# A change to a kernel

A Trainium2 kernel in raw Bass. Each change is traced through the code before it is run; then its result is given, and at the end why.

## The inputs

The reference program's inputs, by name, type and shape:

~~~text
L0_attn_x: float32 [1, 4096, 256]
L0_attn_in_ln_w: float32 [256]
L0_attn_in_ln_b: float32 [256]
L0_attn_q_ln_w: float32 [256]
L0_attn_q_ln_b: float32 [256]
L0_attn_k_ln_w: float32 [256]
L0_attn_k_ln_b: float32 [256]
L0_attn_out_ln_w: float32 [256]
L0_attn_out_ln_b: float32 [256]
L0_attn_W_in: float32 [256, 1024]
L0_attn_W_out: float32 [512, 256]
L0_attn_Wq: float32 [256, 512]
L0_attn_bq: float32 [512]
L0_attn_Wk: float32 [256, 512]
L0_attn_bk: float32 [512]
L0_attn_smear_factor: float32 [16]
L0_attn_log_scale: float32 [16]
L0_ffn_wqkv: float32 [2, 256, 1536]
L0_ffn_q_scale: float32 [2, 64]
L0_ffn_k_scale: float32 [2, 64]
L0_ffn_wo: float32 [2, 512, 256]
L0_ffn_ln_g: float32 [2, 256]
L0_ffn_ln_b: float32 [2, 256]
L0_ffn_w1: float32 [2, 256, 1364]
L0_ffn_b1: float32 [2, 1364]
L0_ffn_w2: float32 [2, 682, 256]
L0_ffn_b2: float32 [2, 256]
~~~

## The kernel

This version passes the check below. Parts that the changes do not touch are left out, as marked.

~~~python
from contextlib import ExitStack
import numpy as np
import concourse.bass as bass
from concourse import mybir
F32 = mybir.dt.float32
F32R = mybir.dt.float32r
ALU = mybir.AluOpType
ACT = mybir.ActivationFunctionType
AX_X = mybir.AxisListType.X
P = 128
D = 256
DC = D // P
TOKENS = 4096
NW = TOKENS // P
# ... lines 15 to 18 left out
MH, MD = 16, 32
ME = MH * MD
MG = ME // P
MR = P // MD
MV = MD + 1
# ... lines 24 to 54 left out
    before = np.where(i >= j, f(0), f(MASKED)).astype(f)
# ... lines 56 to 62 left out
    at, n = {}, 0
    for name, a in parts.items():
        at[name] = (n, n + a.shape[1])
# ... lines 66 to 79 left out
        self.k, self.c, self.low = k, c, low
# ... lines 81 to 83 left out
    def back(self, d):
        return Unit(self.k, self.c - d, self.low - d)
# ... lines 86 to 89 left out
class Steps:
    def __init__(self, sem, names):
        self.sem, self.names, self.next = sem, names.split(), 0
    def done(self, name):
        assert self.names[self.next] == name, (self.names[self.next], name)
        self.next = (self.next + 1) % len(self.names)
        return self.sem
    def at(self, name, unit):
        return len(self.names) * unit.number() + self.names.index(name) + 1
def build(nc, x_d, in_w, in_b, q_w, q_b, k_w, k_b, out_w, out_b, W_in, W_out, Wq, bq, Wk, bk,
# ... lines 100 to 106 left out
    with ExitStack() as ctx:
# ... lines 108 to 113 left out
        def sem(name):
            return ctx.enter_context(nc.semaphore(name))
# ... lines 116 to 130 left out
        wout_s = sb("wout_s", [P, ME // P, D])
        wqkv_s, wqkv_in = sb_halves("wqkv_s", [P, 2, DC, 3 * E])
        wo_s, wo_in = sb_halves("wo_s", [P, 2, E // P, D])
        w1_s = sb("w1_s", [P, DC, 2 * HIDP])
        w2_s = sb("w2_s", [P, HC, D])
        b1_s = [sb(f"b1_s{l}", [P, 2 * HC]) for l in range(LAYERS)]
        b2_s = sb("b2_s", [P, D])
        rot_scale = [sb(f"rot_scale{l}", [P, 4, 2, HD // 2]) for l in range(LAYERS)]
        bias_mix = sb("bias_mix", [P, 4, ME])
        out_w_s = sb("out_w_s", [P, D])
        out_b_s = sb("out_b_s", [P, D])
# ... lines 142 to 149 left out
        x_s = sb("x_s", [P, 2, D])
        xn = sb("xn", [P, 2, D])
        xh = sb("xh", [P, D])
# ... lines 153 to 158 left out
        p_lin = mix_work[:, 2 * ME:3 * ME]
        p_tanh = mix_work[:, 3 * ME:4 * ME]
        att = mix_work[:, :].rearrange("p (r g i) -> p r g i", r=MR, g=MG)
        gate = sb("gate", [P, ME])
# ... lines 163 to 166 left out
        v_mix = sb("v_mix", [P, MH, MV])
# ... lines 168 to 174 left out
        state = sb("state", [P, MG, MR * MV])
        o_den = sb("o_den", [P, 2, 2 * MR])
        o_rec = sb("o_rec", [P, 2, 2 * MR])
        stats_y = sb("stats_y", [P, 6])
        mv_y = sb("mv_y", [P, 2])
        small_y = sb("small_y", [P, 2])
        y_n = sb("y_n", [P, D])
        s_out = sb("s_out", [P, D])
# ... lines 183 to 202 left out
        x1 = sb("x1", [P, 2, D])
        x1_shift = sb("x1_shift", [P, 2, P])
        x1b = sb("x1b", [P, 2, D])
# ... lines 206 to 208 left out
        h_n = sb("h_n", [P, D])
# ... lines 210 to 213 left out
        x2 = sb("x2", [P, D])
        s_in = s_out
        x_in = y_n
        y_tanh = gel[:, 0:2, :].rearrange("p a b -> p (a b)")
        y_out = gate[:, 0:D]
        bank = [ctx.enter_context(nc.psum_tensor(f"bank{i}", [P, 512], F32)) for i in range(8)]
        mix_bank = bank[0:2]
        proj_bank = bank[2]
        att_bank = bank[3:6]
# ... lines 223 to 232 stand in the diff
        proj_act = Steps(sem("proj_act"), "halo xt q k square v qt kt")
        proj_dve = Steps(sem("proj_dve"), "xl sqsum clip cos rot knorm ql kl")
        proj_pool = Steps(sem("proj_pool"), "table other inv")
        att_pe = Steps(sem("att_pe"), "sa0 sa1 sb0 sb1 ta0 ta1 pva tb0 tb1 pvb wo")
        att_act = Steps(sem("att_act"), "ea0 ea1 eb0 ta0 ta1 eb1 pva tb0 tb1 pvb")
        att_dve = Steps(sem("att_dve"), "sa0 ma0 sa1 ma1 sb0 mb0 ra0 na0 ra1 na1 rb0 nb0 sb1 mb1 "
                        "rb1 nb1 la lb x1")
        att_pool = Steps(sem("att_pool"), "x1b")
        mlp_pe = Steps(sem("mlp_pe"), "ht g0 a0 ga w2")
        mlp_act = Steps(sem("mlp_act"), "ht g0 ga")
        mlp_dve = Steps(sem("mlp_dve"), "stat aggr var hn a0 ga x2")
        mlp_pool = Steps(sem("mlp_pool"), "rstd")
        fin_act = Steps(sem("fin_act"), "tanh")
        fin_dve = Steps(sem("fin_dve"), "u us out")
# ... lines 247 to 264 left out
        setup_pe = Steps(sem("setup_pe"), "cols vp q k b1_0 b1_1")
        setup_act = Steps(sem("setup_act"), "scale smear mix_h qkv_0 wo_0 qkv_1 wo_1")
        setup_dve = Steps(sem("setup_dve"), "cols spread bias rneg rcopy smear1 smear2 keep eps half mix_l "
# ... lines 268 to 274 left out
        QKV_CUT = {0: 0, NW: 1}
        WO_CUT = {1: 0, NW + 1: 1}
        W1_FOLD = {1: 0, NW + 2: 1}
# ... lines 278 to 281 left out
        window = lambda u: u if u.low < NW else u.back(NW)
        layer = lambda u: 0 if u.low < NW else 1
        def halved(ap):
            return ap.bitcast(F32R)
        def iterations(eng, body):
            edge = 4
            for first, last in ((0, NW), (NW, UNITS)):
# ... lines 289 to 298 left out
        def turn_bank(u, a):
            return proj_bank if u.low < NW else mix_bank[a]
        def norm_cols(n):
            return cols[:, n * DC:(n + 1) * DC]
        def streams(i):
            return (i if i.low < NW else None,
# ... lines 305 to 307 left out
                    i.back(3) if i.low >= NW + 3 else None)
        @block.sync
        def _(sp):
# ... lines 311 to 330 left out
            sp.dma_start(bias_mix[:, 2, :], everywhere(bq)).then_inc(small_loaded, 16)
            sp.dma_start(bias_mix[:, 3, :], everywhere(bk)).then_inc(small_loaded, 16)
# ... lines 333 to 335 left out
            for r in range(MR):
                sp.dma_start(smear_s[r * MD:(r + 1) * MD, :],
                             smear.rearrange("(g r) -> r g", r=MR)[r:r + 1, :].to_broadcast([MD, MG]),
# ... lines 339 to 343 left out
            def load_wqkv(l):
                sp.dma_start(wqkv_in[:, 1, :, :], wqkv[l].rearrange("(c p) n -> p c n", p=P)).then_inc(wqkv_loaded, 16)
# ... lines 346 to 360 left out
            load_wqkv(0)
# ... lines 362 to 365 left out
            def body(i):
                mix, proj, att_u, mlp_u, fin = streams(i)
                if i.low + 1 < NW:
# ... lines 369 to 373 left out
                elif i.low + 1 < UNITS and i.low + 1 >= NW:
# ... lines 375 to 377 left out
                    if n.low >= NW + 2:
                        sp.wait_ge(proj_pe.sem, proj_pe.at("xt", n.back(2)))
# ... lines 380 to 389 left out
                if proj is not None and layer(proj) == 1:
                    rows = row(window(proj))
                    sp.wait_ge(att_dve.sem, att_dve.at("x1", proj.back(2)))
                    sp.dma_start(x_res[:, proj.parity, :], x2_d[rows, :]).then_inc(res_loaded[proj.parity], 16)
# ... lines 394 to 398 left out
                if mlp_u is not None and layer(mlp_u) == 1:
                    w = window(mlp_u)
                    rows = row(w)
                    if w.low == 0:
                        sp.wait_ge(s_stored, 16 * NW)
                    sp.dma_start(s_in[:, :], s_d[rows, :]).then_inc(s_loaded, 16)
                    sp.dma_start(x_in[:, :], x_f[rows, :]).then_inc(xin_loaded, 16)
                if att_u is not None:
                    a, p = att_u, att_u.parity
                    sp.wait_ge(att_dve.sem, att_dve.at("x1", a))
                    sp.dma_start(x1_shift[1:P, p, :], x1[0:P - 1, p, P:D]).then_inc(shifted[p], 16)
                    if a.back(1).exists():
                        sp.wait_ge(mlp_dve.sem, mlp_dve.at("hn", a.back(1)))
                    if a.low + 1 < UNITS:
                        last = zero_row if a.low == NW - 1 else x1[P - 1:P, p, P:D]
                        sp.dma_start(x1_shift[0:1, 1 - p, :], last).then_inc(shifted[1 - p], 16)
                if mlp_u is not None and mlp_u.low == NW - 1:
                    sp.wait_ge(mlp_pe.sem, mlp_pe.at("ga", mlp_u))
                    load_w1(1)
                if mlp_u is not None and layer(mlp_u) == 0:
                    rows = row(mlp_u)
                    sp.wait_ge(mlp_dve.sem, mlp_dve.at("x2", mlp_u))
                    sp.dma_start(x2_d[rows, :], x2[:, :]).then_inc(x2_stored, 16)
                if mix is not None:
                    rows = row(mix)
                    sp.wait_ge(mix_pool.sem, mix_pool.at("s", mix))
                    sp.dma_start(s_d[rows, :], s_out[:, :]).then_inc(s_stored, 16)
                if proj is not None and proj.low == NW - 1:
                    sp.wait_ge(proj_pe.sem, proj_pe.at("v", proj))
                    load_wqkv(1)
                if att_u is not None and att_u.low == NW - 1:
                    sp.wait_ge(att_pe.sem, att_pe.at("wo", att_u))
                    load_wo(1)
                    sp.wait_ge(att_pool.sem, att_pool.at("x1b", att_u))
                    load_b2(1)
                if mlp_u is not None and mlp_u.low == NW - 1:
                    sp.wait_ge(mlp_pe.sem, mlp_pe.at("w2", mlp_u))
                    load_w2(1)
            iterations(sp, body)
            sp.wait_ge(out_stored, 16 * NW)
            sp.wait_ge(s_stored, 16 * NW)
            sp.wait_ge(x2_stored, 16 * NW)
        @block.gpsimd
        def _(pool):
# ... lines 443 to 449 left out
            pool.memset(v_mix[:, :, MD:MV], 1.0).then_inc(setup_pool, 1)
# ... lines 451 to 454 left out
            def body(i):
                mix, proj, att_u, mlp_u, fin = streams(i)
# ... lines 457 to 462 left out
                if proj is not None:
                    u, p = proj, proj.parity
# ... lines 465 to 470 left out
                    pool.tensor_tensor(rot_t[:, :, :, :],
                                       rot_s[:, p, :, :].unsqueeze(2).to_broadcast([P, 4, 2, HD // 2]),
                                       rot_scale[layer(u)][:, :, :, :], ALU.mult).then_inc(proj_pool.done("table"), 1)
                if proj is not None:
                    u = proj
# ... lines 476 to 479 left out
                    for a in range(2):
                        for s in range(2):
                            ins = pool.tensor_tensor(o5[:, a, :, s, :], r5[:, a, :, 1 - s, :],
                                                     rot_t[:, 2 + a, s, :].unsqueeze(1).to_broadcast([P, H, HD // 2]),
                                                     ALU.mult)
                    ins.then_inc(proj_pool.done("other"), 1)
                if mix is not None:
                    n = mix
                    pool.wait_ge(mix_dve.sem, mix_dve.at("max", n))
                    qk_h = qk.rearrange("p (h d) -> p h d", d=MD)
                    pool.tensor_tensor(qk_h, qk_h, qk_max[:, :].unsqueeze(2).to_broadcast([P, 2 * MH, MD]),
                                       ALU.subtract).then_inc(mix_pool.done("sub"), 1)
                if proj is not None:
                    u, p = proj, proj.parity
                    pool.wait_ge(proj_dve.sem, proj_dve.at("clip", u))
                    root(inv_norm[:, p, :], sq_clip[:, :], 2 * H).then_inc(proj_pool.done("inv"), 1)
                if mix is not None:
                    n = mix
                    pool.wait_ge(mix_dve.sem, mix_dve.at("kinv", n))
                    k_h = qk[:, ME:2 * ME].rearrange("p (h d) -> p h d", d=MD)
                    pool.tensor_tensor(k_h, k_h, k_norm[:, :].unsqueeze(2).to_broadcast([P, MH, MD]),
                                       ALU.mult).then_inc(mix_pool.done("kn"), 1)
                    pool.wait_ge(mix_act.sem, mix_act.at("kt", n))
                    pool.tensor_tensor(kT_mix[:, :, :], kT_raw[:, :, 1:P + 1],
                                       keep_s[:, :].unsqueeze(2).to_broadcast([P, MG, P]),
                                       ALU.mult).then_inc(mix_pool.done("kkeep"), 1)
# ... lines 506 to 511 stand in the diff
                    if window(att_u).low == 0:
                        pool.wait_ge(b2_loaded, 16 * (layer(att_u) + 1))
                    pool.wait_ge(att_dve.sem, att_dve.at("x1", att_u))
                    pool.tensor_tensor(x1b[:, att_u.parity, :], x1[:, att_u.parity, :], b2_s[:, :],
                                       ALU.add).then_inc(att_pool.done("x1b"), 1)
                if i.low + 1 < NW:
                    norm2(i.back(-1))
                if mix is not None:
                    pool.wait_ge(mix_pe.sem, mix_pe.at("o1", mix))
                    pool.tensor_tensor(state[:, :, :], state[:, :, :],
                                       whole_decay.unsqueeze(2).to_broadcast([P, MG, MR * MV]),
                                       ALU.mult).then_inc(mix_pool.done("sdec"), 1)
                if mix is not None:
# ... lines 525 to 531 stand in the diff
                        pool.wait_ge(s_stored, 16 * n.number())
                    pool.wait_ge(mix_pool.sem, mix_pool.at("yw", n))
                    pool.tensor_tensor(s_out[:, :], y_n[:, :], out_b_s[:, :], ALU.add)\
                        .then_inc(mix_pool.done("s"), 1)
            def norm1(n):
# ... lines 537 to 543 left out
        def _(act):
# ... lines 545 to 575 left out
            def body(i):
                mix, proj, a, m, f = streams(i)
                if i.low in QKV_CUT:
                    cut_qkv(QKV_CUT[i.low])
                if proj is not None:
                    act.wait_ge(proj_pe.sem, proj_pe.at("xt", proj))
                    if proj.back(1).exists():
                        act.wait_ge(proj_dve.sem, proj_dve.at("xl", proj.back(1)))
                    if window(proj).low > 0:
# ... lines 585 to 588 left out
                    act.wait_ge(proj_act.sem, proj_act.at("halo", proj))
                    copy(halved(xT[:, 0, :, 1:P + 1]), proj_bank[:, 0:D].rearrange("p (c t) -> p c t", c=DC))\
                        .then_inc(proj_act.done("xt"), 1)
                if mix is not None:
                    act.wait_ge(mix_pe.sem, mix_pe.at("xt", mix))
                    copy(halved(xhT[:, 0, :, :]), mix_bank[0][:, 0:D].rearrange("p (c t) -> p c t", c=DC))\
                        .then_inc(mix_act.done("xt"), 1)
                if f is not None:
                    act.wait_ge(mlp_dve.sem, mlp_dve.at("x2", f))
                    act.activation(y_tanh, x2[:, :], ACT.Tanh, scale=0.5).then_inc(fin_act.done("tanh"), 1)
                if a is not None:
                    exps("a0", a)
                if proj is not None:
                    act.wait_ge(proj_pe.sem, proj_pe.at("q", proj))
# ... lines 603 to 606 left out
                if proj is not None:
                    act.wait_ge(proj_pe.sem, proj_pe.at("k", proj))
                    copy(raw[:, E:2 * E], proj_bank[:, :]).then_inc(proj_act.done("k"), 1)
                if m is not None:
                    act.wait_ge(mlp_pe.sem, mlp_pe.at("ht", m))
                    copy(hT_n[:, :, :], mlp_bank[1][:, 0:D].rearrange("p (c t) -> p c t", c=DC))\
                        .then_inc(mlp_act.done("ht"), 1)
                if proj is not None:
                    act.wait_ge(proj_act.sem, proj_act.at("k", proj))
# ... lines 616 to 619 left out
                if mix is not None:
                    act.wait_ge(mix_pool.sem, mix_pool.at("sub", mix))
                    act.activation(qk, qk, ACT.Exp).then_inc(mix_act.done("exp"), 1)
                if a is not None:
                    exps("b1", a)
                if mix is not None:
                    act.wait_ge(mix_dve.sem, mix_dve.at("p", mix))
                    act.activation(p_tanh, p_lin, ACT.Tanh, scale=0.5).then_inc(mix_act.done("tanh"), 1)
# ... lines 628 to 642 left out
                if mix is not None:
                    act.wait_ge(mix_pe.sem, mix_pe.at("kt", mix))
                    if mix.low > 0:
                        copy(kT_raw[:, :, 0:1], kT_raw[:, :, P:P + 1]).then_inc(mix_act.done("halo"), 1)
                    else:
                        copy(kT_raw[:, :, 0:1], zero_col[:, :].unsqueeze(1).to_broadcast([P, MG, 1]))\
                            .then_inc(mix_act.done("halo"), 1)
                    act.wait_ge(mix_act.sem, mix_act.at("halo", mix))
                    copy(kT_raw[:, :, 1:P + 1], mix_bank[0][:, :].rearrange("p (g i) -> p g i", g=MG))\
                        .then_inc(mix_act.done("kt"), 1)
                if mix is not None:
                    act.wait_ge(mix_pe.sem, mix_pe.at("qt", mix))
                    copy(qT_mix[:, :, :], mix_bank[1][:, :].rearrange("p (g i) -> p g i", g=MG))\
                        .then_inc(mix_act.done("qt"), 1)
# ... lines 657 to 666 left out
                if a is not None:
                    act.wait_ge(att_pe.sem, att_pe.at("pvb", a))
                    copy(halved(oT[:, 0, 2:4, :]), att_bank[0][:, 0:2 * P].rearrange("p (b i) -> p b i", b=2))\
                        .then_inc(att_act.done("pvb"), 1)
                if proj is not None:
                    act.wait_ge(proj_pe.sem, proj_pe.at("v", proj))
                    if a is not None:
                        act.wait_ge(att_pe.sem, att_pe.at("pvb", a))
                    copy(v_loc[:, proj.parity, :], proj_bank[:, :]).then_inc(proj_act.done("v"), 1)
                if proj is not None:
                    act.wait_ge(proj_pe.sem, proj_pe.at("qt", proj))
                    copy(halved(qT[:, 0, :, :]), turn_bank(proj, 0)[:, :].rearrange("p (g i) -> p g i", g=HP))\
                        .then_inc(proj_act.done("qt"), 1)
                if proj is not None:
                    act.wait_ge(proj_pe.sem, proj_pe.at("kt", proj))
# ... lines 682 to 686 left out
                if mix is not None:
                    act.wait_ge(mix_pe.sem, mix_pe.at("gt", mix))
                    copy(goT, mix_bank[0][:, :].rearrange("p (g i) -> p g i", g=MG))\
                        .then_inc(mix_act.done("gt"), 1)
            iterations(act, body)
        @block.vector
        def _(dve):
# ... lines 694 to 713 left out
            def norm2(n):
# ... lines 715 to 718 left out
                dve.tensor_scalar(xn[:, p, :], x_s[:, p, :], mv_x[:, 0:1], small_x[:, 1:2],
                                  ALU.subtract, ALU.mult).then_inc(norm_dve.done("xn"), 1)
                dve.tensor_scalar(small_x[:, 2:3], mv_x[:, 1:2], small_x[:, 1:2], small_x[:, 1:2],
                                  ALU.mult, ALU.mult).then_inc(norm_dve.done("sq"), 1)
# ... lines 723 to 725 left out
            def norm3(n):
                p = n.parity
                dve.wait_ge(norm_pool.sem, norm_pool.at("rstd2", n))
                if n.back(1).exists():
                    dve.wait_ge(mix_pe.sem, mix_pe.at("xt", n.back(1)))
                dve.tensor_scalar(xh[:, :], xn[:, p, :], small_x[:, 3:4], None, ALU.mult)\
                   .then_inc(norm_dve.done("xh"), 1)
            def scores(step, a, b):
# ... lines 734 to 745 left out
                dve.tensor_scalar(neg_max[:, 2 * s:2 * s + 2], row_max[:, 2 * s:2 * s + 2], -QK_SCALE, None,
                                  ALU.mult).then_inc(att_dve.done("m" + step), 1)
# ... lines 748 to 757 left out
            def heads(ap):
                return ap.rearrange("p (h d) -> p h d", d=MD)
            def mix_read(mix, g):
# ... lines 761 to 764 left out
                dve.wait_ge(mix_pe.sem, mix_pe.at("o" + k, mix))
                dve.scalar_tensor_tensor(den, b[:, :, MD], 2.0, q_eps[:, g * MR:(g + 2) * MR],
                                         ALU.mult, ALU.add).then_inc(mix_dve.done("den" + k), 1)
# ... lines 768 to 776 left out
            def state_add(mix, g):
                k = str(g // 2)
                b = mix_bank[g // 2][:, 0:2 * MR * MV].rearrange("p (g c) -> p g c", g=2)
                dve.wait_ge(mix_pe.sem, mix_pe.at("st" + k, mix))
                dve.wait_ge(mix_pool.sem, mix_pool.at("sdec", mix))
                for r in range(MR):
                    rows, cols = slice(r * MD, (r + 1) * MD), slice(r * MV, (r + 1) * MV)
                    ins = dve.tensor_tensor(state[rows, g:g + 2, cols], b[rows, :, cols],
                                            state[rows, g:g + 2, cols], ALU.add)
                ins.then_inc(mix_dve.done("st" + k), 1)
            def decay_scores(mix, r):
                b = mix_bank[r % 2][:, :].rearrange("p (g i) -> p g i", g=MG)
                dve.wait_ge(mix_pe.sem, mix_pe.at(f"s{r}", mix))
                dve.tensor_tensor(att[:, r, 0:MG // 2, :], b[:, 0:MG // 2, :], decay[:, r, :, :], ALU.mult)
                dve.tensor_tensor(att[:, r, MG // 2:MG, :], b[:, MG // 2:MG, :],
                                  causal.unsqueeze(1).to_broadcast([P, MG // 2, P]), ALU.mult)\
                   .then_inc(mix_dve.done(f"s{r}"), 1)
            def hidden_tail(m):
                bias = b1_s[layer(m)]
                dve.wait_ge(mlp_act.sem, mlp_act.at("ga", m))
                for j in range(4, HC):
                    ins = dve.scalar_tensor_tensor(hid[:, j, :], mlp_bank[0][:, (j - 2) * P:(j - 1) * P],
                                                   bias[:, j:j + 1], gel[:, j, :], ALU.add, ALU.mult)
# ... lines 800 to 806 left out
            dve.tensor_copy(bias_mix[:, 0, :], bank[0][:, :])
            dve.tensor_copy(bias_mix[:, 1, :], bank[1][:, :])
            dve.wait_ge(setup_pe.sem, setup_pe.at("k", ONCE))
            dve.tensor_tensor(bias_mix[:, 2, :], bank[2][:, :], bias_mix[:, 2, :], ALU.add)
            dve.tensor_tensor(bias_mix[:, 3, :], bank[3][:, :], bias_mix[:, 3, :], ALU.add)\
               .then_inc(setup_dve.done("bias"), 1)
            for l in range(LAYERS):
                ins = dve.tensor_scalar(rot_scale[l][:, 2:4, 0, :], rot_scale[l][:, 0:2, 1, :], -1.0, None, ALU.mult)
# ... lines 815 to 819 left out
            dve.tensor_scalar(smear_s[:, :], smear_s[:, :], 1.0, None, ALU.add).then_inc(setup_dve.done("smear1"), 1)
# ... lines 821 to 823 left out
            dve.tensor_scalar(keep_s[:, :], smear_s[:, :], -1.0, 1.0, ALU.mult, ALU.add)\
               .then_inc(setup_dve.done("keep"), 1)
            dve.tensor_scalar(head_eps[:, :], head_scale[:, :], 2 * EPS, None, ALU.mult)\
               .then_inc(setup_dve.done("eps"), 1)
            dve.tensor_scalar(out_w_s[:, :], out_w_s[:, :], 0.5, None, ALU.mult)
            dve.tensor_scalar(out_b_s[:, :], out_b_s[:, :], 0.5, None, ALU.mult)\
# ... lines 830 to 832 left out
            def low(w, w_in, c, scale):
                return dve.scalar_tensor_tensor(halved(w[:, 1, c, :]), w_in[:, 1, c, :], norm_cols(scale)[:, c:c + 1],
                                                w[:, 0, c, :], ALU.mult, ALU.subtract)
# ... lines 836 to 840 left out
            def cut_qkv(l):
                dve.wait_ge(setup_act.sem, setup_act.at(f"qkv_{l}", ONCE))
                dve.tensor_tensor(halved(wqkv_s[:, 1, :, :]), wqkv_in[:, 1, :, :], wqkv_s[:, 0, :, :], ALU.subtract)\
                   .then_inc(setup_dve.done(f"qkv_{l}"), 1)
            def cut_wo(l):
                dve.wait_ge(setup_act.sem, setup_act.at(f"wo_{l}", ONCE))
                dve.tensor_tensor(halved(wo_s[:, 1, :, :]), wo_in[:, 1, :, :], wo_s[:, 0, :, :], ALU.subtract)\
                   .then_inc(setup_dve.done(f"wo_{l}"), 1)
            def low_out(a, first, name, steps):
                dve.wait_ge(att_act.sem, att_act.at(name, a))
                dve.tensor_tensor(halved(oT[:, 1, first:first + 2, :]),
                                  att_bank[0][:, 0:2 * P].rearrange("p (b i) -> p b i", b=2),
                                  oT[:, 0, first:first + 2, :], ALU.subtract).then_inc(att_dve.done(steps), 1)
            def low_turned(u, name, done, halves, b):
                dve.wait_ge(proj_act.sem, proj_act.at(name, u))
                dve.tensor_tensor(halved(halves[:, 1]), b[:, :].rearrange("p (g i) -> p g i", g=HP), halves[:, 0],
                                  ALU.subtract).then_inc(proj_dve.done(done), 1)
            def low_x(xt, b):
                return dve.tensor_tensor(halved(xt[:, 1, :, :]), b[:, 0:D].rearrange("p (c t) -> p c t", c=DC),
                                         xt[:, 0, :, :], ALU.subtract)
            def fold(l):
                at = NORM_ROWS + l * 2 * HC
                dve.wait_ge(setup_pe.sem, setup_pe.at(f"b1_{l}", ONCE))
                dve.tensor_tensor(b1_s[l][:, :], proj_bank[:, 0:2 * HC], cols[:, at:at + 2 * HC], ALU.add)\
                   .then_inc(setup_dve.done(f"b1_{l}"), 1)
                for c in range(DC):
                    ins = dve.tensor_scalar(w1_s[:, c, :], w1_s[:, c, :], norm_cols(6 + 2 * l)[:, c:c + 1],
                                            None, ALU.mult)
                ins.then_inc(setup_dve.done(f"w1_{l}"), 1)
            def body(i):
                mix, u, a, m, f = streams(i)
                nxt = i.back(-1) if i.low + 1 < NW else None
                if i.low in QKV_CUT:
                    cut_qkv(QKV_CUT[i.low])
                if i.low in W1_FOLD:
                    fold(W1_FOLD[i.low])
                if u is not None:
                    dve.wait_ge(proj_act.sem, proj_act.at("xt", u))
                    low_x(xT[:, :, :, 1:P + 1], proj_bank).then_inc(proj_dve.done("xl"), 1)
# ... lines 880 to 885 stand in the diff
                    dve.wait_ge(shifted[m.parity], 32 * (m.turn() + 1))
                    dve.bn_stats(stats_h[:, 0:6], x1[:, m.parity, 0:P])
                    dve.bn_stats(stats_h[:, 6:12], x1_shift[:, m.parity, :]).then_inc(mlp_dve.done("stat"), 1)
                    dve.wait_ge(mlp_dve.sem, mlp_dve.at("stat", m))
                    pace()
                    dve.bn_aggr(mv_h[:, :], stats_h[:, :]).then_inc(mlp_dve.done("aggr"), 1)
                    dve.wait_ge(mlp_dve.sem, mlp_dve.at("aggr", m))
                    dve.tensor_scalar(small_h[:, 0:1], mv_h[:, 1:2], EPS, None, ALU.add)\
# ... lines 894 to 896 left out
                if m is not None:
                    dve.wait_ge(mlp_pool.sem, mlp_pool.at("rstd", m))
                    dve.tensor_scalar(h_n[:, 0:P], x1[:, m.parity, 0:P], mv_h[:, 0:1], small_h[:, 1:2],
                                      ALU.subtract, ALU.mult)
                    dve.tensor_scalar(h_n[:, P:D], x1_shift[:, m.parity, :], mv_h[:, 0:1], small_h[:, 1:2],
                                      ALU.subtract, ALU.mult).then_inc(mlp_dve.done("hn"), 1)
# ... lines 903 to 905 left out
                if mix is not None:
                    dve.wait_ge(mix_pe.sem, mix_pe.at("q", mix))
                    dve.tensor_tensor(qk[:, 0:ME], mix_bank[0][:, :], bias_mix[:, 2, :], ALU.add)\
# ... lines 909 to 912 left out
                if f is not None:
                    w = window(f)
                    dve.wait_ge(fin_act.sem, fin_act.at("tanh", w))
                    if w.back(1).exists():
                        dve.wait_ge(out_stored, 16 * w.number())
                    dve.scalar_tensor_tensor(y_out[:, :], y_tanh, 1.0, x2[:, :], ALU.add, ALU.mult)\
# ... lines 919 to 921 left out
                    dve.tensor_tensor(y_out[:, :], y_out[:, :], s_in[:, :], ALU.mult)\
# ... lines 923 to 925 left out
                    dve.tensor_tensor(y_out[:, :], y_out[:, :], x_in[:, :], ALU.add)\
                       .then_inc(fin_dve.done("out"), 1)
                if mix is not None:
                    dve.wait_ge(mix_pe.sem, mix_pe.at("k", mix))
                    dve.tensor_tensor(qk[:, ME:2 * ME], mix_bank[1][:, :], bias_mix[:, 3, :], ALU.add)\
                       .then_inc(mix_dve.done("k"), 1)
                    dve.wait_ge(mix_dve.sem, mix_dve.at("k", mix))
                    dve.tensor_reduce(qk_max[:, :], heads(qk), AX_X, ALU.max).then_inc(mix_dve.done("max"), 1)
                if u is not None:
                    dve.wait_ge(proj_act.sem, proj_act.at("square", u))
                    dve.tensor_reduce(sq_sum[:, :], rot[:, :].rearrange("p (h d) -> p h d", d=HD), AX_X, ALU.add)\
                       .then_inc(proj_dve.done("sqsum"), 1)
                    dve.wait_ge(proj_dve.sem, proj_dve.at("sqsum", u))
                    dve.tensor_scalar(sq_clip[:, :], sq_sum[:, :], 1e-24, None, ALU.max)\
                       .then_inc(proj_dve.done("clip"), 1)
# ... lines 941 to 950 stand in the diff
                if mix is not None:
                    dve.wait_ge(mix_act.sem, mix_act.at("exp", mix))
                    dve.tensor_reduce(qk_sum[:, :], heads(qk), AX_X, ALU.add).then_inc(mix_dve.done("sum"), 1)
                    dve.wait_ge(mix_dve.sem, mix_dve.at("sum", mix))
                    dve.tensor_tensor(k_norm[:, :], qk_sum[:, MH:2 * MH], head_scale[:, :], ALU.mult)\
                       .then_inc(mix_dve.done("kscale"), 1)
                    dve.wait_ge(mix_dve.sem, mix_dve.at("kscale", mix))
# ... lines 958 to 963 stand in the diff
                    four = lambda ap: ap.rearrange("p (a h d) -> p a h d", a=2, h=H)
                    dve.wait_ge(proj_pool.sem, proj_pool.at("table", u))
                    dve.tensor_tensor(four(rot[:, :]), four(raw[:, :]),
                                      rot_t[:, 0:2, :, :].rearrange("p a s f -> p a (s f)").unsqueeze(2)
                                      .to_broadcast([P, 2, H, HD]), ALU.mult).then_inc(proj_dve.done("cos"), 1)
                    dve.wait_ge(proj_pool.sem, proj_pool.at("other", u))
                    dve.wait_ge(proj_dve.sem, proj_dve.at("cos", u))
                    dve.tensor_tensor(rot[:, :], rot[:, :], rot_other[:, :], ALU.add)\
# ... lines 972 to 974 left out
                if a is not None:
                    low_out(a, 0, "pva", "la")
                if mix is not None:
                    dve.wait_ge(mix_pool.sem, mix_pool.at("kkeep", mix))
                    for g in range(MG):
                        ins = dve.scalar_tensor_tensor(kT_mix[:, g, :], kT_raw[:, g, 0:P], smear_s[:, g:g + 1],
                                                       kT_mix[:, g, :], ALU.mult, ALU.add)
                    ins.then_inc(mix_dve.done("ksmear"), 1)
                if u is not None:
# ... lines 984 to 986 left out
                    dve.tensor_tensor(k_h, k_h, inv_norm[:, u.parity, H:2 * H].unsqueeze(2).to_broadcast([P, H, HD]),
                                      ALU.mult).then_inc(proj_dve.done("knorm"), 1)
                if m is not None:
# ... lines 990 to 992 left out
                    for j in range(4):
                        ins = dve.scalar_tensor_tensor(hid[:, j, :], mlp_bank[1][:, j * P:(j + 1) * P],
                                                       bias[:, j:j + 1], gel[:, j, :], ALU.add, ALU.mult)
                    ins.then_inc(mlp_dve.done("a0"), 1)
                if m is not None and mix is None:
                    hidden_tail(m)
                if mix is not None:
                    dve.wait_ge(mix_pe.sem, mix_pe.at("kb", mix))
                    dve.tensor_tensor(heads(k_dec[:, :]), heads(mix_bank[1][:, :]),
# ... lines 1002 to 1018 stand in the diff
                if m is not None and mix is not None:
                    hidden_tail(m)
                if nxt is not None:
                    norm1(nxt)
                if a is not None:
# ... lines 1024 to 1029 left out
                    dve.tensor_tensor(x1[:, a.parity, :], att_bank[1][:, 0:D], res[:, a.parity, :], ALU.add)\
                       .then_inc(att_dve.done("x1"), 1)
                if mix is not None:
                    mix_read(mix, 0)
                if nxt is not None:
# ... lines 1035 to 1044 stand in the diff
                    dve.wait_ge(mlp_pe.sem, mlp_pe.at("w2", m))
                    dve.wait_ge(att_pool.sem, att_pool.at("x1b", m))
                    if layer(m) == 1:
                        dve.wait_ge(x2_stored, 16 * NW)
                    elif m.back(1).exists():
                        dve.wait_ge(x2_stored, 16 * m.number())
                    dve.tensor_tensor(x2[:, :], mlp_bank[1][:, 0:D], x1b[:, m.parity, :], ALU.add)\
                       .then_inc(mlp_dve.done("x2"), 1)
                if mix is not None:
                    b = mix_bank[1][:, 0:D]
                    dve.wait_ge(mix_pe.sem, mix_pe.at("wout", mix))
                    dve.bn_stats(stats_y[:, :], b).then_inc(mix_dve.done("ystat"), 1)
                    dve.wait_ge(mix_dve.sem, mix_dve.at("ystat", mix))
                    pace()
                    dve.bn_aggr(mv_y[:, :], stats_y[:, :]).then_inc(mix_dve.done("yaggr"), 1)
# ... lines 1060 to 1068 stand in the diff
            def mm(out, lhsT, rhs, first, last):
                return pe.matmul(out, lhsT, rhs, start=first, stop=last)
            def mm3(out, left, right, first, last):
                for n, (a, b) in enumerate(((1, 0), (0, 1), (0, 0))):
                    ins = pe.matmul(out, halved(left[:, a]), halved(right[:, b]), start=first and n == 0,
# ... lines 1074 to 1122 left out
            def mix_linear(mix, step, b, w, col):
                for c in range(DC):
                    ins = mm3(b[:, :], xhT[:, :, c, :], w[:, :, c, col:col + ME], c == 0, c == DC - 1)
                ins.then_inc(mix_pe.done(step), 1)
            def proj_linear(u, step, col):
# ... lines 1128 to 1130 left out
                ins.then_inc(proj_pe.done(step), 1)
# ... lines 1132 to 1137 left out
            def out_projection(a):
                if window(a).low == 0:
                    pe.wait_ge(setup_dve.sem, setup_dve.at(f"wo_{layer(a)}", ONCE))
                pe.wait_ge(att_dve.sem, att_dve.at("lb", a))
                for g in range(HP):
                    ins = mm3(att_bank[1][:, 0:D], oT[:, :, g, :], wo_s[:, :, g, :], g == 0, g == HP - 1)
                ins.then_inc(att_pe.done("wo"), 1)
            def turn_q(u):
# ... lines 1146 to 1152 stand in the diff
            def turn_k(u):
                if u.low < NW:
                    pe.wait_ge(proj_dve.sem, proj_dve.at("ql", u))
                pe.wait_ge(proj_dve.sem, proj_dve.at("knorm", u))
                transposes(turn_bank(u, 1), [rot[:, E + g * P:E + (g + 1) * P] for g in range(HP)])\
                    .then_inc(proj_pe.done("kt"), 1)
            def mlp_out(m, first, last):
                if first == 0:
                    if window(m).low == 0:
                        pe.wait_ge(w2_loaded, 16 * W2_DMAS * (layer(m) + 1))
                    pe.wait_ge(mlp_dve.sem, mlp_dve.at("a0", m))
                if last > 4:
                    pe.wait_ge(mlp_dve.sem, mlp_dve.at("ga", m))
                for j in range(first, last):
                    ins = mm(mlp_bank[1][:, 0:D], hid[:, j, :], w2_s[:, j, :], j == 0, j == HC - 1)
                if last == HC:
                    ins.then_inc(mlp_pe.done("w2"), 1)
            def mix_scores(mix, r):
                steps, name = [(mix_act, "kt"), (mix_dve, "kdec"), (mix_dve, "s0"), (mix_dve, "s1")][r]
                pe.wait_ge(steps.sem, steps.at(name, mix))
                rows = slice(r * MD, (r + 1) * MD)
                for g in range(MG):
                    ins = mm(mix_bank[r % 2][:, g * P:(g + 1) * P], kT_mix[rows, g, :], qT_mix[rows, g, :],
                             True, True)
                ins.then_inc(mix_pe.done(f"s{r}"), 1)
            def mix_out(mix, k):
                for g in (2 * k, 2 * k + 1):
                    q_g = qT_dec[:, g, :] if g < MG // 2 else qT_mix[:, g, :]
                    at = (g % 2) * MR * MV
                    mm(mix_bank[k][:, at:at + MR * MV], q_g, state[:, g, :], True, False)
                    for r in range(MR):
                        ins = mm(mix_bank[k][:, at + r * MV:at + (r + 1) * MV], att[:, r, g, :],
                                 v_mix[:, g * MR + r, :], False, r == MR - 1)
                ins.then_inc(mix_pe.done(f"o{k}"), 1)
            def body(i):
# ... lines 1188 to 1190 left out
                if u is not None:
# ... lines 1192 to 1197 left out
                    if u.back(1).exists():
                        if u.low <= NW:
# ... lines 1200 to 1202 left out
                    transposes(proj_bank, [src[:, u.parity, c * P:(c + 1) * P] for c in range(DC)])\
                        .then_inc(proj_pe.done("xt"), 1)
                if mix is not None:
                    pe.wait_ge(norm_dve.sem, norm_dve.at("xh", mix))
                    if mix.back(1).exists():
                        pe.wait_ge(mix_act.sem, mix_act.at("gt", mix.back(1)))
                    transposes(mix_bank[0], [xh[:, c * P:(c + 1) * P] for c in range(DC)])\
                        .then_inc(mix_pe.done("xt"), 1)
                if a is not None:
                    pe.wait_ge(proj_dve.sem, proj_dve.at("kl", a))
                    if a.back(1).exists():
                        pe.wait_ge(att_dve.sem, att_dve.at("lb", a.back(1)))
# ... lines 1215 to 1219 left out
                if u is not None:
                    if window(u).low == 0:
                        pe.wait_ge(setup_dve.sem, setup_dve.at(f"qkv_{layer(u)}", ONCE))
                    pe.wait_ge(proj_dve.sem, proj_dve.at("xl", u))
# ... lines 1224 to 1228 left out
                if mix is not None:
                    pe.wait_ge(mix_dve.sem, mix_dve.at("xl", mix))
                    mix_linear(mix, "q", mix_bank[0], wq_s, 0)
                if u is not None:
                    pe.wait_ge(proj_act.sem, proj_act.at("q", u))
# ... lines 1234 to 1240 stand in the diff
                    if m.back(1).exists():
                        pe.wait_ge(mlp_dve.sem, mlp_dve.at("x2", m.back(1)))
                    transposes(mlp_bank[1], [h_n[:, c * P:(c + 1) * P] for c in range(DC)])\
                        .then_inc(mlp_pe.done("ht"), 1)
# ... lines 1245 to 1249 left out
                if mix is not None:
                    pe.wait_ge(mix_dve.sem, mix_dve.at("q", mix))
                    mix_linear(mix, "v", mix_bank[0], win_s, 0)
                if a is not None:
                    att_turn("a1", a, att_bank[1])
                if mix is not None:
                    pe.wait_ge(mix_dve.sem, mix_dve.at("k", mix))
                    mix_linear(mix, "p", mix_bank[1], win_s, ME)
# ... lines 1258 to 1270 left out
                if mix is not None:
                    pe.wait_ge(mix_act.sem, mix_act.at("exp", mix))
                    pe.wait_ge(mix_dve.sem, mix_dve.at("p", mix))
                    transposes(mix_bank[1], [qk[:, g * P:(g + 1) * P] for g in range(MG)])\
                        .then_inc(mix_pe.done("qt"), 1)
                if mix is not None:
                    pe.wait_ge(mix_pool.sem, mix_pool.at("kn", mix))
                    pe.wait_ge(mix_dve.sem, mix_dve.at("v", mix))
                    transposes(mix_bank[0], [qk[:, ME + g * P:ME + (g + 1) * P] for g in range(MG)])\
                        .then_inc(mix_pe.done("kt"), 1)
# ... lines 1281 to 1298 left out
                if mix is not None:
                    pe.wait_ge(mix_dve.sem, mix_dve.at("ksmear", mix))
                    pe.wait_ge(mix_act.sem, mix_act.at("qt", mix))
                    transposes(mix_bank[1], [kT_mix[:, g, :] for g in range(MG)]).then_inc(mix_pe.done("kb"), 1)
# ... lines 1303 to 1306 left out
                if m is not None and mix is None:
                    mlp_out(m, 0, 4)
# ... lines 1309 to 1312 left out
                if mix is not None:
                    for r in range(MR // 2, MR):
# ... lines 1315 to 1319 left out
                if mix is not None:
                    pe.wait_ge(mix_pool.sem, mix_pool.at("qdec", mix))
                    if mix.back(1).exists():
                        pe.wait_ge(mix_dve.sem, mix_dve.at("st1", mix.back(1)))
                    pe.wait_ge(mix_dve.sem, mix_dve.at("s3", mix))
                    mix_out(mix, 0)
                if m is not None and mix is not None:
                    mlp_out(m, 0, 3)
# ... lines 1328 to 1336 stand in the diff
                        for g in (2 * k, 2 * k + 1):
                            at = (g % 2) * MR * MV
# ... lines 1339 to 1344 stand in the diff
                    transposes(mix_bank[0], [go[:, g * P:(g + 1) * P] for g in range(MG)])\
                        .then_inc(mix_pe.done("gt"), 1)
                if m is not None:
                    mlp_out(m, 5, HC)
                if mix is not None:
                    pe.wait_ge(mix_act.sem, mix_act.at("gt", mix))
                    pe.wait_ge(mix_dve.sem, mix_dve.at("st1", mix))
                    for g in range(MG):
                        ins = mm(mix_bank[1][:, 0:D], goT[:, g, :], wout_s[:, g, :], g == 0, g == MG - 1)
                    ins.then_inc(mix_pe.done("wout"), 1)
# ... lines 1355 to 1358 left out
def kernel(**inputs):
# ... lines 1360 to 1370 left out
    out = nc.dram_tensor("out_0", [1, TOKENS, D], F32, kind="ExternalOutput").ap()
# ... lines 1372 to 1374 left out
~~~

## The check

Each version is built for the chip and then run in the instruction-level simulator with its race detector on. The run must end, and the outputs must be finite and agree with the reference within bounds. A version can fail by a data race, a semaphore race, a deadlock, NaN or inf, wrong values, a read of memory that it has not written, or a refusal by the build. The simulator fills memory that was never written with NaN and refuses most reads of bytes that still belong to an earlier tile. The race detector takes semaphore waits and drains, with what follows from them, as order. Queue order serves between TensorE's matmuls and transposes, except in the row-tile case below; on another engine it does not order a compute instruction's write after an earlier compute instruction's read, whatever the distance. It also counts as data races, when nothing orders them, two engines on one PSUM bank and 32-partition quadrant, reads included; two matmuls from different row tiles of one tiling mode into one bank and quadrant; and two Pool instructions in which different Q7 cores both read or both write the same 16 partitions, the cores being counted from each operand's start partition. A wait on an engine's compute instruction covers its earlier compute instructions. Most reads of SBUF or PSUM bytes last written under another tensor's name are refused, padding included.

## Change 1, to the kernel above

~~~diff
--- before.py
+++ after.py
@@ -223,10 +223,11 @@
         mlp_bank = bank[6:8]
         mix_pe = Steps(sem("mix_pe"), "xt q k v p qt kt kb s0 s1 s2 s3 o0 o1 st0 st1 gt wout")
         mix_act = Steps(sem("mix_act"), "xt exp tanh halo kt qt gt")
-        mix_dve = Steps(sem("mix_dve"), "xl q k max v p sum kscale kinv qeps ksmear kdec gate "
+        mix_dve = Steps(sem("mix_dve"), "xl q k max p sum kscale kinv qeps v ksmear kdec "
                         "s0 s1 s2 s3 den0 rec0 o0 go0 den1 rec1 o1 go1 st0 st1 "
-                        "ystat yaggr yvar yn")
-        mix_pool = Steps(sem("mix_pool"), "sub kn kkeep qdec sdec yrstd yw s")
+                        "ystat yaggr yvar")
+        y_dve = Steps(sem("y_dve"), "yn")
+        mix_pool = Steps(sem("mix_pool"), "sub kn kkeep qdec gatep gate sdec yrstd yw s")
         norm_dve = Steps(sem("norm_dve"), "stat aggr var xn sq var2 xh")
         norm_pool = Steps(sem("norm_pool"), "rstd rstd2")
         proj_pe = Steps(sem("proj_pe"), "xt q k v qt kt")
@@ -506,6 +507,10 @@
                     pool.wait_ge(mix_act.sem, mix_act.at("qt", n))
                     pool.tensor_tensor(qT_dec[:, :, :], qT_mix[:, 0:MG // 2, :], query_decay,
                                        ALU.mult).then_inc(mix_pool.done("qdec"), 1)
+                    pool.wait_ge(mix_act.sem, mix_act.at("tanh", n))
+                    pool.tensor_tensor(gate[:, :], p_tanh, p_lin, ALU.mult).then_inc(mix_pool.done("gatep"), 1)
+                    pool.wait_ge(mix_pool.sem, mix_pool.at("gatep", n))
+                    pool.tensor_tensor(gate[:, :], gate[:, :], p_lin, ALU.add).then_inc(mix_pool.done("gate"), 1)
                 if i.low + 1 < NW:
                     norm1(i.back(-1))
                 if att_u is not None:
@@ -525,7 +530,7 @@
                     n = mix
                     pool.wait_ge(mix_dve.sem, mix_dve.at("yvar", n))
                     root(small_y[:, 1:2], small_y[:, 0:1], 1).then_inc(mix_pool.done("yrstd"), 1)
-                    pool.wait_ge(mix_dve.sem, mix_dve.at("yn", n))
+                    pool.wait_ge(y_dve.sem, y_dve.at("yn", n))
                     pool.tensor_tensor(y_n[:, :], y_n[:, :], out_w_s[:, :], ALU.mult)\
                         .then_inc(mix_pool.done("yw"), 1)
                     if n.back(1).exists():
@@ -880,6 +885,11 @@
                 if mix is not None:
                     dve.wait_ge(mix_act.sem, mix_act.at("xt", mix))
                     low_x(xhT, mix_bank[0]).then_inc(mix_dve.done("xl"), 1)
+                if 1 <= i.low <= NW:
+                    y = i.back(1)
+                    dve.wait_ge(mix_pool.sem, mix_pool.at("yrstd", y))
+                    dve.tensor_scalar(y_n[:, :], mix_bank[1][:, 0:D], mv_y[:, 0:1], small_y[:, 1:2], ALU.subtract, ALU.mult)\
+                       .then_inc(y_dve.done("yn"), 1)
                 if a is not None:
                     scores("a0", a, att_bank[0])
                 if m is not None:
@@ -941,10 +951,6 @@
                 if a is not None:
                     scores("b1", a, att_bank[2])
                 if mix is not None:
-                    dve.wait_ge(mix_pe.sem, mix_pe.at("v", mix))
-                    dve.tensor_tensor(v_mix[:, :, 0:MD], heads(mix_bank[0][:, :]), heads(bias_mix[:, 0, :]),
-                                      ALU.add).then_inc(mix_dve.done("v"), 1)
-                if mix is not None:
                     dve.wait_ge(mix_pe.sem, mix_pe.at("p", mix))
                     dve.tensor_tensor(p_lin, mix_bank[1][:, :], bias_mix[:, 1, :], ALU.add)\
                        .then_inc(mix_dve.done("p"), 1)
@@ -958,6 +964,10 @@
                     dve.reciprocal(k_norm[:, :], k_norm[:, :]).then_inc(mix_dve.done("kinv"), 1)
                     dve.tensor_tensor(q_eps[:, :], qk_sum[:, 0:MH], head_eps[:, :], ALU.mult)\
                        .then_inc(mix_dve.done("qeps"), 1)
+                if mix is not None:
+                    dve.wait_ge(mix_pe.sem, mix_pe.at("v", mix))
+                    dve.tensor_tensor(v_mix[:, :, 0:MD], heads(mix_bank[0][:, :]), heads(bias_mix[:, 0, :]),
+                                      ALU.add).then_inc(mix_dve.done("v"), 1)
                 if a is not None:
                     weigh("b1", a)
                 if u is not None:
@@ -1002,17 +1012,16 @@
                                       key_decay.unsqueeze(2).to_broadcast([P, MH, MD]), ALU.mult)\
                        .then_inc(mix_dve.done("kdec"), 1)
                 if mix is not None:
-                    dve.wait_ge(mix_act.sem, mix_act.at("tanh", mix))
-                    dve.scalar_tensor_tensor(gate[:, :], p_tanh, 1.0, p_lin, ALU.add, ALU.mult)\
-                       .then_inc(mix_dve.done("gate"), 1)
-                if a is not None:
-                    low_out(a, 2, "pvb", "lb")
-                if mix is not None:
                     decay_scores(mix, 0)
                 if u is not None:
                     low_turned(u, "qt", "ql", qT, turn_bank(u, 0))
                 if mix is not None:
-                    for r in range(1, MR):
+                    decay_scores(mix, 1)
+                if a is not None:
+                    low_out(a, 2, "pvb", "lb")
+                if mix is not None:
+                    dve.wait_ge(mix_pool.sem, mix_pool.at("gate", mix))
+                    for r in range(2, MR):
                         decay_scores(mix, r)
                 if u is not None:
                     low_turned(u, "kt", "kl", kT[:, :, :, u.parity, :], turn_bank(u, 1))
@@ -1035,10 +1044,10 @@
                     norm2(nxt)
                 if mix is not None:
                     mix_read(mix, 2)
+                if mix is not None:
+                    state_add(mix, 0)
                 if nxt is not None:
                     norm3(nxt)
-                if mix is not None:
-                    state_add(mix, 0)
                 if mix is not None:
                     state_add(mix, 2)
                 if m is not None:
@@ -1060,9 +1069,6 @@
                     dve.wait_ge(mix_dve.sem, mix_dve.at("yaggr", mix))
                     dve.tensor_scalar(small_y[:, 0:1], mv_y[:, 1:2], EPS, None, ALU.add)\
                        .then_inc(mix_dve.done("yvar"), 1)
-                    dve.wait_ge(mix_pool.sem, mix_pool.at("yrstd", mix))
-                    dve.tensor_scalar(y_n[:, :], b, mv_y[:, 0:1], small_y[:, 1:2], ALU.subtract, ALU.mult)\
-                       .then_inc(mix_dve.done("yn"), 1)
             iterations(dve, body)
         @block.tensor
         def _(pe):
@@ -1146,7 +1152,7 @@
                 if u.low < NW:
                     pe.wait_ge(proj_act.sem, proj_act.at("v", u))
                 if u.low == NW:
-                    pe.wait_ge(mix_dve.sem, mix_dve.at("yn", u.back(1)))
+                    pe.wait_ge(y_dve.sem, y_dve.at("yn", u.back(1)))
                 pe.wait_ge(proj_dve.sem, proj_dve.at("rot", u))
                 transposes(turn_bank(u, 0), [rot[:, g * P:(g + 1) * P] for g in range(HP)])\
                     .then_inc(proj_pe.done("qt"), 1)
@@ -1234,7 +1240,7 @@
                     proj_linear(u, "k", E)
                 if mix is not None:
                     if mix.back(1).exists():
-                        pe.wait_ge(mix_dve.sem, mix_dve.at("yn", mix.back(1)))
+                        pe.wait_ge(y_dve.sem, y_dve.at("yn", mix.back(1)))
                     mix_linear(mix, "k", mix_bank[1], wk_s, 0)
                 if m is not None:
                     pe.wait_ge(mlp_dve.sem, mlp_dve.at("hn", m))
@@ -1328,9 +1334,7 @@
                 if mix is not None:
                     mix_out(mix, 1)
                 if m is not None and mix is not None:
-                    mlp_out(m, 3, 5)
-                if m is not None and mix is None:
-                    mlp_out(m, 4, 5)
+                    mlp_out(m, 3, 4)
                 if mix is not None:
                     for k in range(2):
                         pe.wait_ge(mix_dve.sem, mix_dve.at(f"o{k}", mix))
@@ -1339,6 +1343,8 @@
                             ins = mm(mix_bank[k][:, at:at + MR * MV], k_dec[:, g * P:(g + 1) * P],
                                      v_mix[:, g * MR:(g + 1) * MR, :].rearrange("p h d -> p (h d)"), True, True)
                         ins.then_inc(mix_pe.done(f"st{k}"), 1)
+                if m is not None:
+                    mlp_out(m, 4, 5)
                 if mix is not None:
                     pe.wait_ge(mix_dve.sem, mix_dve.at("st0", mix))
                     pe.wait_ge(mix_dve.sem, mix_dve.at("go1", mix))
~~~

### Trace

1. Hunks in order.
 - Steps lists: `v` moves after `qeps`, `gate` and `yn` leave `mix_dve`, a semaphore `y_dve` appears with "yn", and `mix_pool` gains "gatep gate".
 - Pool, after `qdec`: two tensor_tensor instructions build `gate` from `p_tanh` and `p_lin` (SBUF, [128, 512]).
 - Pool: the wait before `yw` becomes `y_dve` yn.
 - DVE, after mix `xl`: `yn` of the previous unit, for `1 <= i.low <= NW`. It reads `mix_bank[1]`, `mv_y` and `small_y`, and writes `y_n`.
 - DVE: `v` moves from before `p` to after `qeps`.
 - DVE: the gate instruction goes. `low_out(a, 2, "pvb", "lb")` moves after s1, and a wait on Pool's gate stands before s2 and s3.
 - DVE: `state_add(mix, 0)` moves ahead of `norm3(nxt)`.
 - DVE: the old `yn` at the body's end goes, together with its `yrstd` wait.
 - PE: two waits are renamed to `y_dve`. The `mlp_out` ranges change: 3..4, then 4..5 after the st matmuls.

2. Counter orders. DVE now issues xl, q, k, max, p, sum, kscale, kinv, qeps, v, ksmear, kdec, s0..s3, reads, st0, st1, ystat, yaggr, yvar, which matches the string. Pool issues sub, kn, kkeep, qdec, gatep, gate, sdec, yrstd, yw, s, also a match. `y_dve` has one name, so `at("yn", y)` is number+1. Units 0..31 give 32 increments, from i = 1..32.

3. Gate on Pool. Operands are SBUF tiles, so the Trainium skill's rule (GPSIMD engine reference) that GpSimd has no PSUM access is kept. RAW: `mix_act.at("tanh", n)` follows act's wait on `p`, so both inputs are complete. The second instruction waits on gatep. WAR against unit n-1's read of `gate` by DVE: tanh(n) follows `mix_dve` p(n), whose count is above go1(n-1). WAR on `p_lin` and `p_tanh`: with `att` viewing `mix_work` as four blocks of 512, r=2 is `p_lin` and r=3 is `p_tanh`. DVE waits on gate before r=2, while s0 and s1 write only columns 0..1023. These accesses are ordered.

4. The moved `v`. DVE reads bank 0 after `mix_pe` v. PE's `kt`, the next bank 0 writer, waits on `mix_dve.at("v", n)`. Could it cycle? kinv needs sum, which needs act `exp`, which needs Pool `sub` and `max`; none needs v or kt. PE also needs `p` for qt, now issued before v. No cycle arises there.

5. The moved lb, state and mlp pieces. lb needs act pvb. PE's out_projection waits on lb, and where it sits among the score matmuls is partly left out; lb is still ahead of the s2 wait. st0 before norm3 waits on PE st0 and Pool `sdec`; PE st0 needs DVE o0 and o1, already issued by `mix_read`. `mlp_out(m, 4, 5)` waits on `ga`, which DVE issues in `hidden_tail` before `mix_read`. In units without mix the split 0..4, 4..5 is unchanged.

6. Middle trip of yn, i = 10. DVE does xl(10), then waits on yrstd(9) and writes `y_n` from bank 1. Earlier `y_n` readers are Pool's yw(8) and s(8), which the yrstd(9) count covers. PE's next bank 1 writer, k(10), waits on yn(9). `mv_y` and `small_y` are rewritten only in the later ystat group and by Pool's yrstd, which waits on yvar. Can Pool, blocked in iteration 9 on yn(9), starve DVE? DVE needs xh(10), hence rstd2(10); `norm2(i.back(-1))` precedes the yn wait on Pool. A middle trip runs.

7. Who else hangs on yn(n)? SP in iteration n does `sp.wait_ge(mix_pool.sem, mix_pool.at("s", mix))` before storing `s_out`. Pool's s(n) comes after yw(n), which comes after the wait on yn(n). Formerly yn(n) was issued in DVE iteration n. Now SP sits at that wait until DVE is inside iteration n+1. The question is what SP issues after it that DVE needs before yn.

8. Boundary, n = 31 (NW - 1). SP's iteration 31 order is: wait mix_pool s(31); store `s_d`; then `if proj is not None and proj.low == NW - 1:` wait proj_pe v, `load_wqkv(1)`. So the layer 1 qkv weights are requested only after s(31). If the hidden stream offset made proj later than i, the load would come in a still later SP iteration, again behind s(31).

9. DVE iteration 32. The body starts with `if i.low in QKV_CUT: cut_qkv(QKV_CUT[i.low])`; QKV_CUT holds `NW: 1`, so `cut_qkv(1)` runs first. Its first line is `dve.wait_ge(setup_act.sem, setup_act.at("qkv_1", ONCE))`. Act's cut_qkv(1) is called at the top of its own iteration 32. Its body is left out, but it produces `wqkv_s[:, 0]`, the high half of the weights that `load_wqkv(1)` puts in `wqkv_in[:, 1]`. DVE subtracts that half from the same loaded data, with no load wait of its own printed, so the load wait has to lie in act's part.

10. Closing the loop:
 - DVE at cut_qkv(1) needs act qkv_1.
 - Act qkv_1 needs the wqkv_loaded increment of `load_wqkv(1)`.
 - SP issues that load only after mix_pool s(31).
 - Pool s(31) needs y_dve yn(31).
 - DVE issues yn(31) in iteration 32, under `1 <= i.low <= NW`, after cut_qkv(1) in its in-order stream.

 Does another instruction supply yn(31)? The old issue at the end of DVE iteration 31 is removed, and only the new block increments `y_dve`. Does the load have another issuer? The only other printed call is `load_wqkv(0)` in setup. The cycle is closed.

11. The other boundary input is sound: SP's branch `i.low + 1 >= NW` stands at the top of iteration 31, before the s wait, so unit 32's source appears to be fetched in time. This does not help, because the cut comes first.

12. Ranking. No unordered access was found in the printed lines. The cycle at the layer boundary holds on every schedule, since it consists of program order and semaphore waits. Its one unprinted link, act's wait on the reloaded weights, is what makes the earlier version correct. The forecast is that units 0..30 complete normally, then DVE, act, SP and Pool stop around the move from 31 to 32.

Verdict before the run: it deadlocks (chance of passing: 4 in 100).

### Result

The version deadlocked.

~~~text
DeadlockException: Deadlock detected!
simulate(): machine quiescent with 19 timeline(s) still parked — deadlock:
  core 0 I-1868: parked on SemWait { wait: SyncWait { sync_type: semaphore, id: 137, ant_name: Some("wqkv_loaded"), wait_mode: sem_ge_imm, wait_value: Some(32), wait_reg: None }, receive_overhead_ns: 8 }
  core 0 I-280: parked on SemWait { wait: SyncWait { sync_type: semaphore, id: 104, ant_name: Some("mix_pool"), wait_mode: sem_ge_imm, wait_value: Some(320), wait_reg: None }, receive_overhead_ns: 0 }
  core 0 I-4270: parked on SemWait { wait: SyncWait { sync_type: semaphore, id: 144, ant_name: Some("setup_act"), wait_mode: sem_ge_imm, wait_value: Some(6), wait_reg: None }, receive_overhead_ns: 7 }
[cut]
~~~

## Trying a fix

Steps 8 to 10 found this. In the cut message, 320 is `mix_pool` s(31), SP's wait (10 × 31 + 10); `wqkv_loaded` 32 is act's wait for the second load; `setup_act` 6 is `qkv_1`, awaited in DVE's `cut_qkv(1)`. SP must request that load before waiting for s(31).

~~~diff
--- before.py
+++ after.py
@@ -421,11 +421,11 @@
                     sp.wait_ge(mlp_dve.sem, mlp_dve.at("x2", mlp_u))
                     sp.dma_start(x2_d[rows, :], x2[:, :]).then_inc(x2_stored, 16)
+                if proj is not None and proj.low == NW - 1:
+                    sp.wait_ge(proj_pe.sem, proj_pe.at("v", proj))
+                    load_wqkv(1)
                 if mix is not None:
                     rows = row(mix)
                     sp.wait_ge(mix_pool.sem, mix_pool.at("s", mix))
                     sp.dma_start(s_d[rows, :], s_out[:, :]).then_inc(s_stored, 16)
-                if proj is not None and proj.low == NW - 1:
-                    sp.wait_ge(proj_pe.sem, proj_pe.at("v", proj))
-                    load_wqkv(1)
                 if att_u is not None and att_u.low == NW - 1:
                     sp.wait_ge(att_pe.sem, att_pe.at("wo", att_u))
~~~

The load now depends on PE's v(31), which needs neither yn(31) nor s(31), so act and DVE can finish the cut and DVE can reach yn(31). The load keeps its v wait, hence its protection against PE's reads, and no count changes. The remaining risk is a left-out wait between the cut and yn(31) that leads back to SP, or a race that the early stop hid; the printed lines show neither. Chance of passing: 87 in 100.

The patched version passed the check.

The run confirms that the reordered SP program ends and passes the check; it was not run on a chip. The patch cures the cycle and keeps the whole change; the store of s(31) now waits for v(31) as well. "SP must request that load before waiting" is too strong: DVE could also issue yn(31) ahead of the cut. "act's wait for the second load" is a guess at a left-out line.

## Why change 1 failed

The deciding rule comes from the code and the message: an engine stopped at a wait issues nothing behind it. Before the change, DVE issued yn(31) at the end of iteration 31, ahead of any layer 1 cut. A chip would be harmed too, since the Trainium skill's page on debugging hangs lists unsatisfiable semaphore waits as a cause; this is not run on one.

The trace in hindsight. The forecast was right. Step 10 decided it, joining the SP order of steps 7 and 8 to the DVE order of step 9. One clause is false: step 5 says that PE's st0 needs DVE o0 and o1, but the loop waits on `o{k}` for each `k`, so st0 waits on o0, and the wait on o1 stands before st1. This does not touch the verdict. Step 12's forecast that units 0..30 complete normally is too broad: `NW + 2: 1` in `W1_FOLD` puts the MLP two iterations behind, so its unit 30 was due in iteration 32, behind the cut where DVE stopped. Step 9 rested on a left-out line, act's wait for the loaded weights; the message shows an instruction parked on the second load but names no engine, and act is the likely one. Step 8 left the proj offset open, but either offset kept the load behind s(31). Step 11's fetch of unit 32's source stays partly unprinted. The patched version passes with the moved gate, `v` and yn untouched, which fits the closures of steps 3, 4 and 6 in the simulator.

To carry over. When a step is postponed into the next loop iteration, list every engine that waits on it, directly or through another engine, and check that nothing issued behind those waits feeds a wait standing ahead of the postponed step, above all at a layer boundary where weights are reloaded.
